# A change to a kernel

A Trainium2 kernel in raw Bass. Each change is traced through the code before it is run; then its result is given, and at the end why.

## The inputs

From the reference program:

~~~python
kernel_name = 'mk_flamingo_gated_d2_seqx_r4_e16a57'
~~~

The reference program's inputs, by name, type and shape:

~~~text
x: float32 [4, 1024, 256]
ctx_1024: float32 [4, 64, 256]
mask_Bx1x1xS2_bf1: bool [4, 1, 1, 64]
g_xattn: float32 [2]
g_ffn: float32 [2]
L0_xattn_Wq: float32 [256, 256]
L0_xattn_Wk: float32 [256, 256]
L0_xattn_Wv: float32 [256, 256]
L0_xattn_Wo: float32 [256, 256]
L0_ffn_input_ids: int32 [2, 128]
L0_ffn_gate_w: float32 [16, 256]
L0_ffn_gate_b: float32 [16]
L0_ffn_w13: float32 [16, 256, 256]
L0_ffn_w2: float32 [16, 256, 128]
L0_ffn_w13_s: float32 [256, 256]
L0_ffn_w2_s: float32 [256, 128]
L1_xattn_Wq: float32 [256, 256]
L1_xattn_Wkv: float32 [256, 512]
L1_xattn_Wout: float32 [256, 256]
L1_xattn_bout: float32 [256]
L1_ffn_weight: float32 [256, 256]
L1_ffn_ln_gamma: float32 [256]
L1_ffn_ln_beta: float32 [256]
~~~

## The kernel

This version passes the check below. Parts that the changes do not touch are left out, as marked.

~~~python
from contextlib import ExitStack
import concourse.bass as bass
from concourse import mybir
import numpy as np
ACT = mybir.ActivationFunctionType
ALU = mybir.AluOpType
AX = mybir.AxisListType
F32, F16, BF16 = mybir.dt.float32, mybir.dt.float16, mybir.dt.bfloat16
U8, U32 = mybir.dt.uint8, mybir.dt.uint32
RADD = bass.bass_isa.ReduceOp.add
RMAX = bass.bass_isa.ReduceOp.max
P = 128
B, L, D = 4, 1024, 256
CTX = 64
H, DH = 16, 16
KH = D // P
NT = B * L // P
CH = 512
TC = CH // P
E = 16
NE = E + 1
# ... lines 22 to 24 left out
WS = 64.0
# ... lines 26 to 30 left out
PARTS = 3
# ... lines 32 to 41 left out
class Ring:
# ... lines 43 to 49 left out
    def bank(self, name):
        return self.first + self.names.index(name) % RING
    def full(self, c, name):
        return c * len(self.names) + self.full_before + self.names.index(name) + 1
# ... lines 54 to 57 left out
    def free(self, c, name):
# ... lines 59 to 67 left out
class Order:
    def __init__(self, eng, sem, base):
        self.eng, self.sem, self.base, self.n = eng, sem, base, 0
    def mark(self, ins):
        self.n += 1
        ins.then_inc(self.sem, 1)
    def wait(self):
        self.eng.wait_ge(self.sem, self.base + self.n)
    def hold(self, tick):
        hold(self.eng, self.sem, self.base + self.n, tick)
def flamingo(nc, x, ctxT, mask, g_xattn, g_ffn, wqT0, wkT0, wvT0, woT0, gwT, gb, w13T, w2T, w13sT, w2sT,
# ... lines 79 to 82 left out
    with ExitStack() as ctx:
        def sb(name, shape, dt):
            return ctx.enter_context(nc.sbuf_tensor(name, shape, dt))
        ps = ctx.enter_context(nc.psum_tensor("ps", [P, 8, 512], F32))
        x_sb = sb("x_sb", [P, NT, D], F32)
        region0 = sb("region0", [P, NT * D], F32)
# ... lines 89 to 92 left out
        def view(region, name, shape, dt):
            size = 1
            for s in shape[1:]:
                size *= s
            words = size * mybir.dt.size(dt) // 4
            off = at.get(region.name, 0)
            at[region.name] = off + words
            assert off + words <= region.shape[1], (name, off + words)
            v = region[0:shape[0], off:off + words]
            if dt != F32:
                v = v.bitcast(dt)
            if len(shape) > 2:
                names = "abcd"[:len(shape) - 1]
                v = v.rearrange(f"p ({' '.join(names)}) -> p {' '.join(names)}",
                                **dict(zip(names[1:], shape[2:])))
            return v
# ... lines 109 to 113 left out
        identb = sb("identb", [P, P], BF16)
# ... lines 115 to 127 left out
        LN_MARKS = 2
        def ln_vector(eng, order, c, eps, s_var, s_rstd, s_xn, free=None):
            for j in range(TC):
                ins = eng.bn_stats(stats[:, j, :], tile_of(c * TC + j))
            order.mark(ins)
            order.hold(s_tick)
            for j in range(TC):
                ins = eng.bn_aggr(mv[:, j, :], stats[:, j, :])
            order.mark(ins)
            order.wait()
            eng.tensor_scalar(ve[:], mv[:, :, 1], eps, None, ALU.add).then_inc(s_var, 1)
            eng.wait_ge(s_rstd, c + 1)
            if free:
                eng.wait_ge(*free)
            for j in range(TC):
                eng.tensor_scalar(xn[:, j, :], tile_of(c * TC + j), mv[:, j, 0:1], rstd[:, j:j + 1],
                                  ALU.subtract, ALU.mult).then_inc(s_xn, 1)
# ... lines 145 to 147 left out
        class Pe:
# ... lines 149 to 151 left out
            def slot(self, name):
                return ps[:, self.ring.bank(name), :]
# ... lines 154 to 159 left out
            def full(self, ins):
                ins.then_inc(self.full_sem, 1)
# ... lines 162 to 170 left out
        def credit(ins, sem, n=1):
            ins.then_inc(sem, n)
# ... lines 173 to 177 left out
        w13h = view(region2, "w13h", [P, NE, KH * D], F16)
        w13l = view(region2, "w13l", [P, NE, KH * D], F16)
        w2h = view(region2, "w2h", [P, NE, D], F16)
        w2l = view(region2, "w2l", [P, NE, D], F16)
# ... lines 182 to 187 left out
        kT_sb = view(small, "kT", [P, KH, B * CTX], F32)
        bd = view(small, "bd", [P, 8], F32)
        mrow = view(small, "mrow", [P, B * CTX // 4], F32).bitcast(U8)
# ... lines 191 to 203 stand in the diff
                for dst, src in ((ctxT_sb, ctxT), (wkT_sb, wkT0), (wvT_sb, wvT0), (wqT_sb, wqT0), (woT_sb, woT0),
# ... lines 205 to 218 stand in the diff
                act.dma_start(tg[:, 0:2], g_xattn.partition_broadcast(P)).then_inc(s_gate, 16)
                act.dma_start(tg[:, 2:4], g_ffn.partition_broadcast(P)).then_inc(s_gate, 16)
# ... lines 221 to 225 left out
                for c in range(2 * B):
                    act.dma_start(x_sb[:, c * TC:(c + 1) * TC, :],
# ... lines 228 to 237 stand in the diff
                nc.gpsimd.memset(ident[:], 0.0).then_inc(s_pself, 1)
                nc.gpsimd.memset(identb[:], 0.0).then_inc(s_pself, 1)
                nc.gpsimd.memset(bd[:], 1.0).then_inc(s_pself, 1)
                nc.gpsimd.memset(vbd[:], 0.0).then_inc(s_pself, 1)
                nc.gpsimd.memset(onesb[:], 1.0)
                nc.gpsimd.memset(half[:], -0.5).then_inc(s_pself, 1)
                pool.wait_ge(s_pself, 5)
                for m in (ident, identb):
                    nc.gpsimd.affine_select(out=m[:], in_=m[:], compare_op=ALU.not_equal, fill=1.0, base=0,
                                            pattern=[[-1, P]], channel_multiplier=1)
                nc.gpsimd.affine_select(out=bd[:], in_=bd[:], compare_op=ALU.is_ge, fill=0.0, base=0,
                                        pattern=[[-DH, 8]], channel_multiplier=1).then_inc(s_pself, 1)
                pool.wait_ge(s_pself, 6)
                nc.gpsimd.affine_select(out=bd[:], in_=bd[:], compare_op=ALU.is_ge, fill=0.0, base=DH - 1,
                                        pattern=[[DH, 8]], channel_multiplier=-1).then_inc(s_const, 1)
            @block.tensor
            def _(pe):
                pe.wait_ge(s_in, 7 * 16)
                for m in range(KH):
                    for kh in range(KH):
                        ins = nc.tensor.matmul(ps[:, m, 0:B * CTX], wkT_sb[:, kh, m * P:(m + 1) * P],
                                               ctxT_sb[:, kh, :], start=kh == 0, stop=kh == KH - 1)
                    ins.then_inc(s_kT, 1)
                for b in range(B):
                    for dup in range(2):
                        for kh in range(KH):
                            ins = nc.tensor.matmul(ps[64 * dup:64 * dup + CTX, 2 + b, 0:D],
                                                   ctxT_sb[:, kh, b * CTX:(b + 1) * CTX], wvT_sb[:, kh, :],
                                                   start=kh == 0, stop=kh == KH - 1)
                    ins.then_inc(s_v, 1)
            @block.vector
            def _(dve):
# ... lines 270 to 282 left out
                dve.wait_ge(s_kT, KH)
# ... lines 284 to 286 left out
                for m in range(KH):
                    for j in range(8):
                        nc.vector.tensor_scalar(kbd[:, m, :, j * CTX:(j + 1) * CTX],
                                                kT_sb[:, m, :].rearrange("p (b k) -> p b k", b=B),
                                                bd[:, j:j + 1], None, ALU.mult)
                dve.wait_ge(s_v, B)
                for b in range(B):
                    for dup in range(2):
                        r = slice(64 * dup, 64 * dup + CTX)
# ... lines 296 to 308 stand in the diff
        oT = view(small, "oT", [P, KH, CH], F32)
        vcur = view(small, "vcur", [P, H // 2 * 32], F32)
# ... lines 311 to 313 left out
        junk = view(small, "junk", [P, 4], F32)
        with ExitStack() as sc:
            def sem(name):
                return sc.enter_context(nc.semaphore("a_" + name))
# ... lines 318 to 321 left out
            ring = Ring(queries + rest, before=(4, 4, 0))
            ring_last = Ring(rest, before=(4 + (CHUNKS - 1) * 16, 4 + (CHUNKS - 1) * OF_ACT, (CHUNKS - 1) * OF_DVE))
            s_full, s_act, s_dve = sem("bank_full"), sem("act_moved"), sem("dve_moved")
# ... lines 325 to 331 stand in the diff
                        body(b * 2 + h, h, b, b + h, True)
                body(CHUNKS - 2, 0, B - 1, B - 1, False)
            @block.gpsimd
            def _(pool):
                def normalise(c):
                    for j in range(TC):
                        pool.wait_ge(s_rsum, c * TC + j + 1)
                        pr = prob[:, j, :].rearrange("p (h k) -> p h k", k=CTX)
                        nc.gpsimd.tensor_tensor(pr, pr, rsum[:, j, :].unsqueeze(2).to_broadcast([P, H, CTX]),
                                                ALU.mult).then_inc(s_prob, 1)
                def body(c, h, b, b_next, more):
                    if h == 0:
                        pool.wait_ge(s_act, c * OF_ACT + 4 + CREDIT)
                        nc.gpsimd.tensor_copy(vcur[:], vbd[:, bass.ds(b, 1), :].rearrange("p a n -> p (a n)")).then_inc(s_vcur, 1)
                    if more:
                        ln_pool(nc.gpsimd, c + 2, s_var, s_rstd)
                    normalise(c + 1)
                ln_pool(nc.gpsimd, 0, s_var, s_rstd)
                ln_pool(nc.gpsimd, 1, s_var, s_rstd)
                normalise(0)
                chunks(pool, body)
# ... lines 353 to 358 stand in the diff
                def move_queries(rg, c):
# ... lines 360 to 363 left out
                def exp(c, j):
                    act.wait_ge(s_shift, c * TC + j + 1 + 2)
                    nc.scalar.activation(prob[:, j, :], prob[:, j, :], ACT.Exp, scale=SCALE).then_inc(s_exp, 1)
# ... lines 367 to 369 left out
                def move_outputs(rg, c):
                    for k in range(KH):
# ... lines 372 to 377 stand in the diff
                    for j in range(1, TC):
                        exp(c + 1, j)
# ... lines 380 to 392 stand in the diff
                    dve.wait_ge(s_scores, c * TC + j + 1)
                    order.mark(nc.vector.tensor_reduce(nmx[:, j, :], s3, AX.X, ALU.max, negate=True))
# ... lines 395 to 404 left out
                def add(rg, period, c):
                    for k in range(2):
                        dve.wait_ge(s_full, rg.full(period, f"o{k}"))
                        xt = x_sb[:, bass.ds(c * TC + 2 * k, 2), :].rearrange("p t d -> p (t d)")
                        nc.vector.scalar_tensor_tensor(out=xt, in0=ps[:, rg.bank(f"o{k}"), :], scalar=tg[:, 0:1],
                                                       in1=xt, op0=ALU.mult, op1=ALU.add).then_inc(s_dve, 1)
# ... lines 411 to 418 left out
                FIRST, EACH = 2 * LN_MARKS + 2 * TC, LN_MARKS + 2 * TC
                def body(c, h, b, b_next, more):
# ... lines 421 to 433 stand in the diff
                sems = (s_full, s_act, s_dve)
                pe_first, pe, pe_last = (Pe(nc.tensor, rg, sems) for rg in (ring_first, ring, ring_last))
                def queries_of(pe, period, c):
                    for kh in range(KH):
                        pe.wait_free(period, f"x{kh}")
                        for j in range(TC):
                            if kh == 0:
                                eng.wait_ge(s_xn, c * TC + j + 1)
# ... lines 442 to 520 left out
        cT = view(region1, "cT", [P, 2 * CH], BF16)
# ... lines 522 to 536 left out
        chosen = view(small, "chosen", [P, E], F32)
        comb = view(small, "comb", [P, E], F32)
        crest = view(small, "crest", [P, E], F32)
        csum = view(small, "csum", [P, 2], F32)
        cparts = view(small, "cparts", [P, PARTS * E], BF16)
        junk = view(small, "junk", [P, 4], F32)
        CB = 2
        xT_ps = ps[:, 3, 0:D].rearrange("p (k n) -> p k n", k=KH)
        lg_ps = ps[:, 3, D:D + E]
        ct_ps = ps[0:PARTS * E, 3, D + 2 * E:D + 2 * E + P // 2].bitcast(BF16)
        with ExitStack() as sc:
            def sem(name):
                return sc.enter_context(nc.semaphore("e_" + name))
# ... lines 550 to 567 stand in the diff
            @block.sync
            def _(sp):
                sp.dma_start(gw_sb[:], gwT.rearrange("(k p) n -> p k n", p=P)).then_inc(s_in, 16)
                sp.dma_start(gbb[:], gb.partition_broadcast(P)).then_inc(s_in, 16)
                sp.wait_ge(s_in, 32)
            @block.gpsimd
            def _(pool):
# ... lines 575 to 579 left out
                nc.gpsimd.memset(cT[:], 0.0).then_inc(s_const, 1)
                for part in range(PARTS):
                    pool.wait_ge(s_const, 3 + part)
                    nc.gpsimd.affine_select(out=selE[:], in_=selE[:], compare_op=ALU.not_equal, fill=1.0, base=-E * part,
                                            pattern=[[-1, E], [0, P]], channel_multiplier=1).then_inc(s_const, 1)
                with pool.Fori(0, NT) as f:
                    pool.wait_ge(s_var, f + 1)
                    nc.gpsimd.tensor_tensor(rstd[:, 0:1], ve[:, 0:1], half[:, 0:1], ALU.pow).then_inc(s_rstd, 1)
                    pool.wait_ge(s_nlg, f + 1)
                    nc.gpsimd.tensor_tensor(eg[:], euler[:], nlg[:], ALU.pow).then_inc(s_exp, 1)
            @block.scalar
            def _(act):
                act.wait_ge(s_const, 6)
                credit(nc.scalar.activation(junk[:, 1:2], half[:, 0:1], ACT.Copy), s_cT, 1)
                def high(f):
                    act.wait_ge(s_xT, f + 1)
                    nc.scalar.activation(xh[:, :, slot(f)], xT_ps, ACT.Copy).then_inc(s_xh, 1)
                def move_comb(f):
                    act.wait_ge(s_ct, f + 1)
                    nc.scalar.activation(cT[0:PARTS * E, slot(f)], ct_ps, ACT.Copy).then_inc(s_cT, 1)
# ... lines 600 to 608 stand in the diff
                        f, k = (c + 1) * TC + t, PER * t + 1
                        silu(c, k, 1)
                        if route:
                            high(f)
# ... lines 613 to 618 left out
            def _(dve):
                credit(nc.vector.memset(junk[:, 3:4], 0.0), s_yread, 1)
                credit(nc.vector.memset(junk[:, 2:3], 0.0), s_t, 1)
                dve.wait_ge(s_in, 32)
                dve.wait_ge(s_const, 6)
                nc.vector.tensor_scalar(gwh[:], gw_sb[:], WS, None, ALU.mult).then_inc(s_gw, 1)
                dve.wait_ge(s_gw, 1)
# ... lines 626 to 632 stand in the diff
                    order.wait()
                    nc.vector.tensor_scalar(ve[:, 0:1], mv[:, 0, 1:2], 1e-5, None, ALU.add).then_inc(s_var, 1)
                    dve.wait_ge(s_rstd, f + 1)
                    nc.vector.tensor_scalar(xn[:, 0, :], tile_of(f), mv[:, 0, 0:1], rstd[:, 0:1],
                                            ALU.subtract, ALU.mult).then_inc(s_xn, 1)
                def low(f):
                    dve.wait_ge(s_xh, f + 1)
                    nc.vector.tensor_tensor(xl[:, :, slot(f)], xT_ps, xh[:, :, slot(f)], ALU.subtract).then_inc(s_xl, 1)
                def negate(f):
# ... lines 642 to 648 stand in the diff
                    dve.wait_ge(s_exp, f + 1)
                    step(nc.vector.tensor_scalar(e1[:], eg[:], 1.0, None, ALU.add))
# ... lines 651 to 656 left out
                    step(nc.vector.tensor_copy(idxf[:], idx[:]))
                    step(nc.vector.tensor_tensor(eq[:], iota[:].unsqueeze(1).to_broadcast([P, TOPK, E]),
# ... lines 659 to 665 stand in the diff
                    step(nc.vector.tensor_reduce(chosen[:], eq[:].rearrange("p r e -> p e r"), AX.X, ALU.add))
                    step(nc.vector.tensor_tensor(comb[:], chosen[:], sg[:], ALU.mult))
                    step(nc.vector.tensor_reduce(csum[:, 0:1], comb[:], AX.X, ALU.add))
                    step(nc.vector.reciprocal(csum[:, 1:2], csum[:, 0:1]))
                    step(nc.vector.tensor_scalar(comb[:], comb[:], csum[:, 1:2], ROUTE_SCALE, ALU.mult, ALU.mult))
                    step(nc.vector.tensor_copy(cparts[:, 0:E], comb[:]))
                    step(nc.vector.tensor_tensor(crest[:], comb[:], cparts[:, 0:E], ALU.subtract))
# ... lines 673 to 679 stand in the diff
                    t = s_buf[:, par, :]
                    if not (isinstance(k, int) and k == 0):
                        t = t_buf[:, par, :]
                        nc.vector.tensor_tensor(t, ps[:, CB, :], s_buf[:, par, :], ALU.mult).then_inc(s_t, 1)
                        dve.wait_ge(s_t, c * E + k + 1)
                    order.mark(nc.vector.scalar_tensor_tensor(out=h_buf[:, par, :], in0=ps[:, 5 + 2 * par, :],
                                                              scalar=1.0 / WS, in1=t, op0=ALU.mult, op1=ALU.mult))
                    order.wait()
# ... lines 688 to 699 stand in the diff
                        f, k = (c + 1) * TC + t, PER * t + 1
                        for i, beside in enumerate(((norm,), (low, negate), (choose,), (weigh,))):
# ... lines 702 to 705 left out
                    xt = x_sb[:, bass.ds(c * TC, TC), :].rearrange("p t d -> p (t d)")
                    nc.vector.scalar_tensor_tensor(out=xt, in0=ps[:, 0:2, :].rearrange("p a n -> p (a n)"), scalar=tgw[:, 0:1],
                                                   in1=xt, op0=ALU.mult, op1=ALU.add).then_inc(s_yread, 1)
                chunks(dve, tile, chunk)
            @block.tensor
            def _(pe):
# ... lines 712 to 718 stand in the diff
                    ins.then_inc(s_xT, 1)
                def logits(f):
                    pe.wait_ge(s_xl, f + 1)
                    n = 0
                    for kh in range(KH):
                        for xt, wt in ((xh, gwh), (xh, gwl), (xl, gwh)):
                            ins = nc.tensor.matmul(lg_ps, xt[:, kh, slot(f)], wt[:, kh, :], start=n == 0, stop=n == 5)
                            n += 1
                    ins.then_inc(s_lg, 1)
                def comb_transposed(f):
                    hold(pe, s_cp, f + 1, s_tick)
                    nc.tensor.transpose(ct_ps, cparts[:], identb[:]).then_inc(s_ct, 1)
                def gate_up(c, k, par):
                    def w(t, kh, half_):
                        return t[:, bass.ds(k, 1), kh * D + half_ * P:kh * D + half_ * P + P].rearrange("p a n -> p (a n)")
                    cols = bass.ds((c % 2) * CH, CH)
                    for half_ in range(2):
                        o = ps[:, 4 + 2 * par + half_, :]
                        n = 0
                        for kh in range(KH):
                            for wt, xt in ((w13h, xh), (w13h, xl), (w13l, xh)):
                                ins = nc.tensor.matmul(o, w(wt, kh, half_), xt[:, kh, cols], start=n == 0, stop=n == 5)
                                n += 1
                    if not (isinstance(k, int) and k == 0):
                        pe.wait_ge(s_t, c * E + k)
# ... lines 744 to 746 left out
                def down(c, k, par, last=False):
                    pe.wait_ge(s_h, c * NE + k + 1)
                    for j in range(TC):
                        o = ps[:, j // 2, (j % 2) * D:(j % 2 + 1) * D]
                        for n, (ht, wt) in enumerate(((hh, w2h), (hh, w2l), (hl, w2h))):
                            ins = nc.tensor.matmul(o, ht[:, par, j * P:(j + 1) * P],
                                                   wt[:, bass.ds(k, 1), :].rearrange("p a n -> p (a n)"),
# ... lines 754 to 763 stand in the diff
                    pe.wait_ge(s_yread, c + 1)
                    for a in range(2):
                        nc.tensor.matmul(ps[:, a, :], onesb[:], zeros[:], start=True, stop=False, skip_group_check=True)
                    with pe.Fori(0, TC) as t:
                        f, k = (c + 1) * TC + t, PER * t + 1
                        for i in range(PER):
                            gate_up(c, k + i, (1 + i) % 2)
                            if i == 1 and route:
# ... lines 772 to 777 stand in the diff
                    down(c, E, 0, last=True).then_inc(s_y, 1)
                chunks(pe, tile, chunk)
        reset(region1, region2, small)
        qp = view(region1, "qp", [P, PARTS, KH, L], BF16)
        kp = view(region1, "kp", [P, PARTS, KH, KEYS], BF16)
# ... lines 783 to 789 left out
        junk = view(small, "junk", [P, 4], F32)
        KCH = ((0, CH), (CH, CH), (2 * CH, CTX))
        VT = ((0, 2), (2, 2), (4, 2), (6, 1), (7, 1), (8, 1))
        with ExitStack() as sc:
            def sem(name):
                return sc.enter_context(nc.semaphore("r_" + name))
            QN = [f"q{m}{h}" for h in range(2) for m in range(KH)]
            KN = [f"k{m}{n}" for n in range(3) for m in range(KH)]
            ring = Ring([(f"x{k}{h}", "act") for h in range(2) for k in range(KH)] + [(n, "dve") for n in QN + KN] +
                        [(f"v{n}", "act") for n in range(len(VT))])
            N_ACT, N_SPLIT = 4 + len(VT), len(QN + KN)
            s_full, s_act, s_dve = sem("bank_full"), sem("act_moved"), sem("dve_moved")
            s_var, s_rstd, s_xn = sem("var"), sem("rstd"), sem("xn")
            s_in, s_ctx, s_const, s_self = sem("in"), sem("ctx"), sem("const"), sem("self")
            s_high, s_parts, s_stored = sem("high"), sem("parts"), sem("stored")
            SELF = 2 * LN_MARKS + N_SPLIT
            STORES = 2 * 2 * PARTS + NG
            block = sc.enter_context(nc.Block())
# ... lines 808 to 828 left out
            def _(pool):
                credit(nc.gpsimd.memset(junk[:, 0:1], 0.0), s_stored, 1)
                nc.gpsimd.memset(vs[:, KT - 1], 0.0).then_inc(s_const, 1)
                pool.wait_ge(s_const, 1)
                nc.gpsimd.memset(vs[:, :, :, DH:32], 1.0).then_inc(s_const, 1)
                with pool.Fori(0, 2 * B) as c:
                    ln_pool(nc.gpsimd, c, s_var, s_rstd)
            @block.scalar
            def _(act):
                credit(nc.scalar.activation(junk[:, 1:2], half[:, 0:1], ACT.Copy), s_act, CREDIT)
                act.wait_ge(s_const, 2)
                with act.Fori(0, B) as b:
# ... lines 841 to 846 left out
                    for name in QN + KN:
                        m, n = int(name[1]), int(name[2])
                        off, size = KCH[n]
                        act.wait_ge(s_full, ring.full(b, name))
                        nc.scalar.activation((qp if name[0] == "q" else kp)[:, 0, m, off:off + size],
                                             ps[:, ring.bank(name), 0:size], ACT.Copy).then_inc(s_high, 1)
                    for n, (t0, nt) in enumerate(VT):
                        rows = P if t0 < KT - 1 else KEYS - (KT - 1) * P
                        act.wait_ge(s_full, ring.full(b, f"v{n}"))
                        nc.scalar.activation(vs[0:rows, t0:t0 + nt, :, 0:DH],
                                             ps[0:rows, ring.bank(f"v{n}"), 0:nt * D].rearrange("p (t h d) -> p t h d", t=nt, d=DH),
                                             ACT.Copy).then_inc(s_act, 1)
# ... lines 859 to 869 stand in the diff
                        parts = (qp if name[0] == "q" else kp)[:, :, m, off:off + size]
                        dve.wait_ge(s_high, b * N_SPLIT + i + 1)
                        nc.vector.tensor_tensor(rest[:, i % 2, 0:size], ps[:, ring.bank(name), 0:size], parts[:, 0],
                                                ALU.subtract).then_inc(s_dve, 1)
                        dve.wait_ge(s_dve, ring.moved(b, name)[1])
                        order.mark(nc.vector.tensor_copy(parts[:, 1], rest[:, i % 2, 0:size]))
# ... lines 876 to 882 stand in the diff
                eng.wait_ge(s_in, 3 * 16)
                with eng.Fori(0, B) as b:
                    for h in range(2):
                        for k in range(KH):
                            name = f"x{k}{h}"
                            pe.wait_free(b, name)
                            for j in range(TC):
                                if k == 0:
                                    eng.wait_ge(s_xn, (b * 2 + h) * TC + j + 1)
                                ins = nc.tensor.transpose(pe.slot(name)[:, j * P:(j + 1) * P], xn[:, j, k * P:(k + 1) * P], ident[:])
                            pe.full(ins)
                    pe.wait_moved(b, "x11")
# ... lines 895 to 931 left out
        mparts = view(small, "mparts", [P, L // P, PARTS * G], BF16)
        rc = view(small, "rc", [P, 2, TC * G], F32)
        junk = view(small, "junk", [P, 4], F32)
# ... lines 935 to 941 stand in the diff
            if n * G <= CH:
# ... lines 943 to 989 left out
        with ExitStack() as sc:
            def sem(name):
                return sc.enter_context(nc.semaphore("c_" + name))
            s_load = [sem(f"load{i}") for i in range(NBUF)]
            s_const, s_self = sem("const"), sem("self")
            s_sfull, s_sread = sem("s_full"), sem("s_read")
# ... lines 996 to 998 left out
            SELF = 6
            block = sc.enter_context(nc.Block())
# ... lines 1001 to 1008 left out
            def _(sp):
                def load(v, buf):
                    for slot in range(6):
                        r = slice(slot * DH, (slot + 1) * DH)
                        for dst, dram, part in ((qa, q_parts, Q_SLOTS[slot]), (ka, k_parts, K_SLOTS[slot])):
                            src = dram.rearrange("b k a c r n -> (b k a) c r n")[bass.ds(v, 1), part]
                            sp.dma_start(dst[r, buf], src.rearrange("x (h d) n -> d (x h) n", d=DH)).then_inc(s_load[buf], 16)
                    sp.dma_start(vg[:, buf], v_parts[bass.ds(v, 1)].rearrange("x p n -> p (x n)")).then_inc(s_load[buf], 16)
# ... lines 1017 to 1059 left out
            def _(act):
# ... lines 1061 to 1065 left out
                def body(u, r, i):
                    for n, (k, h0) in enumerate(t_list):
# ... lines 1068 to 1075 left out
                        if nq > CH // 2:
                            src, dst = ps[0:rows, b0:b0 + 2, 0:nq], pT[0:rows, k % 2, h0:h0 + 2, 0:nq]
                        else:
                            src = ps[0:rows, b0:b0 + 2, :].rearrange("p a (h n) -> p (a h) n", h=2)[:, :, 0:nq]
                            dst = pT[0:rows, k % 2, :, 0:nq]
# ... lines 1081 to 1084 left out
            def _(dve):
                credit(nc.vector.memset(junk[:, 2:3], 0.0), s_sread, FREE)
                nc.vector.memset(ka[STACK:MR], 1.0).then_inc(s_const, 1)
                def consume(base, marks, items, u, first=N_FIRST):
                    order = Order(dve, s_self, marks)
                    n = 0
                    for kind, i in items:
                        if kind not in RINGED:
                            continue
                        bank = ps[:, S_BANKS[(n + first) % FREE], :]
# ... lines 1095 to 1131 left out
            def _(pe):
                def run(items, base, u, buf, third, nxt, first=N_FIRST):
                    n = 0
                    for kind, i in items:
                        if kind in RINGED:
                            bank = ps[:, S_BANKS[(n + first) % FREE], :]
# ... lines 1138 to 1211 left out
        junk = view(small, "junk", [P, 4], F32)
        with ExitStack() as sc:
            def sem(name):
                return sc.enter_context(nc.semaphore("o_" + name))
# ... lines 1216 to 1219 left out
            ring = Ring(products(0) + products(1), before=(4, 2, 2))
            ring_last = Ring(products(0) + [("y0", "act"), ("y1", "act")], previous=["dve", "dve", "act", "act"],
                             before=(4 + (B - 1) * 12, 2 + (B - 1) * 8, 2 + (B - 1) * 4))
            s_full, s_act, s_dve = sem("bank_full"), sem("act_moved"), sem("dve_moved")
            s_var, s_rstd, s_xn = sem("var"), sem("rstd"), sem("xn")
            s_self, s_onc = sem("self"), sem("onc")
            block = sc.enter_context(nc.Block())
# ... lines 1227 to 1232 left out
            def _(pool):
                with pool.Fori(0, CHUNKS) as c:
                    ln_pool(nc.gpsimd, c, s_var, s_rstd)
            @block.scalar
            def _(act):
# ... lines 1238 to 1245 left out
                def move_x(rg, period, names, c):
                    for k, name in enumerate(names):
                        act.wait_ge(s_full, rg.full(period, name))
                        nc.scalar.activation(xgT[:, k, bass.ds(c * CH, CH)], ps[:, rg.bank(name), :], ACT.Identity,
                                             scale=gambet[:, 0, k:k + 1], bias=gambet[:, 1, k:k + 1]).then_inc(s_act, 1)
# ... lines 1251 to 1261 left out
            def _(dve):
# ... lines 1263 to 1276 left out
                def body(rg, period, h, c, more):
                    add(rg, period, h, c + 1)
                    ln_vector(nc.vector, Order(dve, s_self, (c + 1) * LN_MARKS), c + 1, 1e-3, s_var, s_rstd, s_xn,
                              free=(s_full, rg.full(period, f"x1{h}")))
# ... lines 1281 to 1304 left out
                def transposes(rg, period, names, c):
                    pe = sides[rg]
                    for k, name in enumerate(names):
                        pe.wait_free(period, name)
                        for j in range(TC):
                            if k == 0:
                                eng.wait_ge(s_xn, c * TC + j + 1)
                            ins = nc.tensor.transpose(pe.slot(name)[:, j * P:(j + 1) * P], xn[:, j, k * P:(k + 1) * P], ident[:])
                        pe.full(ins)
# ... lines 1314 to 1322 left out
        with ExitStack() as sc:
            def sem(name):
                return sc.enter_context(nc.semaphore("f_" + name))
            s_self, s_part, s_all, s_xq, s_y, s_added, s_out = (sem("self"), sem("part"), sem("all"), sem("xq"), sem("y"),
                                                                sem("added"), sem("out"))
            block = sc.enter_context(nc.Block())
            @block.gpsimd
            def _(pool):
                pool.wait_ge(s_part, 1)
                nc.gpsimd.partition_all_reduce(sc1[:, 2:3], sc1[:, 0:1], P, RMAX).then_inc(s_all, 1)
                nc.gpsimd.partition_all_reduce(sc1[:, 3:4], sc1[:, 1:2], P, RADD).then_inc(s_all, 1)
# ... lines 1334 to 1376 left out
            def _(pe):
                pe.wait_ge(s_part, 2)
                with pe.Fori(0, B) as b:
                    for h in range(2):
                        c = b * 2 + h
                        pe.wait_ge(s_xq, c + 1)
                        for j in range(TC):
                            for kh in range(KH):
                                ins = nc.tensor.matmul(ps[:, 2 * h + j // 2, (j % 2) * D:(j % 2 + 1) * D],
                                                       xq[:, h, kh, j * P:(j + 1) * P], wf_sb[:, kh, :],
                                                       start=kh == 0, stop=kh == KH - 1)
                        ins.then_inc(s_y, 1)
            @block.sync
            def _(sp):
                with sp.Fori(0, 2 * B) as c:
                    sp.wait_ge(s_added, c + 1)
                    sp.dma_start(out[bass.ds(c * CH, CH), :].rearrange("(t p) d -> p t d", p=P),
                                 x_sb[:, bass.ds(c * TC, TC), :]).then_inc(s_out, 16)
                sp.wait_ge(s_out, 2 * B * 16)
# ... lines 1396 to 1402 left out
    ins = {
        "x": a["x"].reshape(B * L, D),
        "ctxT": t(a["ctx_1024"].reshape(B * CTX, D)),
        "mask": a["mask_Bx1x1xS2_bf1"].reshape(B, CTX).view(np.uint8),
        "g_xattn": a["g_xattn"], "g_ffn": a["g_ffn"],
        "wqT0": t(a["L0_xattn_Wq"]), "wkT0": t(a["L0_xattn_Wk"]), "wvT0": t(a["L0_xattn_Wv"]), "woT0": t(a["L0_xattn_Wo"]),
# ... lines 1409 to 1424 left out
~~~

## The check

Each version is built for the chip and then run in the instruction-level simulator with its race detector on. The run must end, and the outputs must be finite and agree with the reference within bounds. A version can fail by a data race, a semaphore race, a deadlock, NaN or inf, wrong values, a read of memory that it has not written, or a refusal by the build. The simulator fills memory that was never written with NaN and refuses most reads of bytes that still belong to an earlier tile.

## Change 1, to the kernel above

~~~diff
--- before.py
+++ after.py
@@ -191,13 +191,14 @@
         mneg = view(small, "mneg", [P, B * CTX], F32)
         maskb = sb("maskb", [P, B, 512], BF16)
         onesb = sb("onesb", [P, P], BF16)
-        stage = view(region0, "stage", [P, 2, 3 * D], F32)
+        STAGES = 4
+        stage = view(region0, "stage", [P, STAGES + 1, 3 * D], F32)
         with ExitStack() as sc:
             def sem(name):
                 return sc.enter_context(nc.semaphore("p_" + name))
             s_in, s_x, s_gate, s_out = sem("in"), sem("x"), sem("gate"), sem("out")
             s_const, s_self, s_pself = sem("const"), sem("self"), sem("pself")
-            s_kT, s_v, s_stage, s_staged, s_hi = sem("kT"), sem("v"), [sem("stage0"), sem("stage1")], sem("staged"), sem("hi")
+            s_kT, s_v = sem("kT"), sem("v")
             block = sc.enter_context(nc.Block())
             @block.sync
             def _(sp):
@@ -205,14 +206,6 @@
                                  (wf_sb[:], wf)):
                     sp.dma_start(dst, src.rearrange("(k p) n -> p k n", p=P)).then_inc(s_in, 16)
                 sp.dma_start(mrow[0:1, :], mask.rearrange("b s -> (b s)").unsqueeze(0)).then_inc(s_in, 16)
-                for k in range(NE):
-                    if k >= 2:
-                        sp.wait_ge(s_staged, k - 1)
-                    w13 = w13sT if k == 0 else w13T[:, k - 1, :]
-                    w2 = w2sT if k == 0 else w2T[:, k - 1, :]
-                    sp.dma_start(stage[:, k % 2, 0:2 * D].rearrange("p (k n) -> p k n", k=KH),
-                                 w13.rearrange("(k p) n -> p k n", p=P)).then_inc(s_stage[k % 2], 16)
-                    sp.dma_start(stage[:, k % 2, 2 * D:3 * D], w2).then_inc(s_stage[k % 2], 16)
                 sp.wait_ge(s_in, 7 * 16)
             @block.scalar
             def _(act):
@@ -228,10 +221,6 @@
                                   x[c * CH:(c + 1) * CH, :].rearrange("(t p) d -> p t d", p=P)).then_inc(s_x, 16)
                 act.wait_ge(s_gate, 5 * 16)
                 nc.scalar.activation(tg[:], tg[:], ACT.Tanh).then_inc(s_gate, 1)
-                for k in range(NE):
-                    act.wait_ge(s_stage[k % 2], 32 * (k // 2 + 1))
-                    nc.scalar.activation(w13h[:, k, :], stage[:, k % 2, 0:2 * D], ACT.Copy, scale=WS)
-                    nc.scalar.activation(w2h[:, k, :], stage[:, k % 2, 2 * D:3 * D], ACT.Copy, scale=WS).then_inc(s_hi, 1)
                 act.wait_ge(s_x, 2 * B * 16)
             @block.gpsimd
             def _(pool):
@@ -296,13 +285,6 @@
                         nc.vector.tensor_copy(
                             vbd[r, b, :].rearrange("p (a c) -> p a c", c=32)[:, :, dup * DH:(dup + 1) * DH],
                             ps[r, 2 + b, 0:D].rearrange("p (a c) -> p a c", c=32)[:, :, dup * DH:(dup + 1) * DH])
-                for k in range(NE):
-                    dve.wait_ge(s_hi, k + 1)
-                    nc.vector.scalar_tensor_tensor(out=w13l[:, k, :], in0=stage[:, k % 2, 0:2 * D], scalar=WS,
-                                                   in1=w13h[:, k, :], op0=ALU.mult, op1=ALU.subtract)
-                    nc.vector.scalar_tensor_tensor(out=w2l[:, k, :], in0=stage[:, k % 2, 2 * D:3 * D], scalar=WS,
-                                                   in1=w2h[:, k, :], op0=ALU.mult,
-                                                   op1=ALU.subtract).then_inc(s_staged, 1)
         at["small"] = small_base
         xnT = view(small, "xnT", [P, KH, CH], F32)
         qT = view(small, "qT", [P, KH, CH], F32)
@@ -325,7 +307,26 @@
             s_var, s_rstd, s_xn = sem("var"), sem("rstd"), sem("xn")
             s_scores, s_shift, s_exp, s_rsum, s_prob = (sem("scores"), sem("shifted"), sem("exp"), sem("rsum"), sem("prob"))
             s_self, s_vcur = sem("self"), sem("vcur")
+            s_stage, s_high, s_staged = [sem(f"stage{i}") for i in range(STAGES + 1)], sem("high"), sem("staged")
             block = sc.enter_context(nc.Block())
+            def experts_beside(h, b):
+                return [(b * STAGES + 2 * h + i + 1, 2 * h + i, b + 1) for i in range(2)]
+            SHARED = (0, STAGES, 1)
+            def packed(t, k):
+                return t[:, bass.ds(k, 1), :].rearrange("p a n -> p (a n)")
+            @block.sync
+            def _(sp):
+                def load(at_, w13, w2):
+                    sp.dma_start(stage[:, at_, 0:2 * D].rearrange("p (k n) -> p k n", k=KH),
+                                 w13.rearrange("(k p) n -> p k n", p=P)).then_inc(s_stage[at_], 16)
+                    sp.dma_start(stage[:, at_, 2 * D:3 * D], w2).then_inc(s_stage[at_], 16)
+                load(STAGES, w13sT, w2sT)
+                with sp.Fori(0, E // STAGES) as b:
+                    for at_ in range(STAGES):
+                        e = b * STAGES + at_
+                        sp.wait_ge(s_staged, e + 1)
+                        load(at_, w13T[:, bass.ds(e, 1), :].rearrange("p a n -> p (a n)"),
+                             w2T[:, bass.ds(e, 1), :].rearrange("p a n -> p (a n)"))
             def chunks(eng, body):
                 with eng.Fori(0, B - 1) as b:
                     for h in range(2):
@@ -353,6 +354,10 @@
             @block.scalar
             def _(act):
                 credit(nc.scalar.activation(junk[:, 1:2], half[:, 0:1], ACT.Copy), s_act, CREDIT)
+                def high(k, at_, n):
+                    act.wait_ge(s_stage[at_], n * 32)
+                    nc.scalar.activation(packed(w13h, k), stage[:, at_, 0:2 * D], ACT.Copy, scale=WS)
+                    nc.scalar.activation(packed(w2h, k), stage[:, at_, 2 * D:3 * D], ACT.Copy, scale=WS).then_inc(s_high, 1)
                 def move(rg, c, name, dst):
                     act.wait_ge(s_full, rg.full(c, name))
                     nc.scalar.activation(dst, ps[:, rg.bank(name), :], ACT.Copy).then_inc(s_act, 1)
@@ -372,6 +377,8 @@
                         move(rg, c, f"oT{k}", oT[:, k, :])
                 def body(c, h, b, b_next, more):
                     move_queries(ring, c)
+                    for expert in experts_beside(h, b):
+                        high(*expert)
                     move_probs(ring, c)
                     exp(c + 1, 0)
                     move_outputs(ring, c)
@@ -380,13 +387,26 @@
                 move_queries(ring_first, 0)
                 for j in range(TC):
                     exp(0, j)
+                high(*SHARED)
                 chunks(act, body)
+                for expert in experts_beside(1, B - 1):
+                    high(*expert)
                 move_probs(ring_last, 0)
                 move_outputs(ring_last, 0)
             @block.vector
             def _(dve):
                 credit(nc.vector.memset(junk[:, 2:3], 0.0), s_dve, CREDIT)
                 credit(nc.vector.memset(junk[:, 3:4], 0.0), s_shift, 2)
+                credit(nc.vector.memset(junk[:, 0:1], 0.0), s_staged, STAGES)
+                def low(k, signal=True):
+                    at_ = k[1]
+                    dve.wait_ge(s_high, k[0] + 1)
+                    nc.vector.scalar_tensor_tensor(out=packed(w13l, k[0]), in0=stage[:, at_, 0:2 * D], scalar=WS,
+                                                   in1=packed(w13h, k[0]), op0=ALU.mult, op1=ALU.subtract)
+                    ins = nc.vector.scalar_tensor_tensor(out=packed(w2l, k[0]), in0=stage[:, at_, 2 * D:3 * D], scalar=WS,
+                                                         in1=packed(w2h, k[0]), op0=ALU.mult, op1=ALU.subtract)
+                    if signal:
+                        ins.then_inc(s_staged, 1)
                 def shift(c, j, order):
                     bank = 2 * (j % 2)
                     s3 = ps[:, bank:bank + 2, :].rearrange("p a (h k) -> p (a h) k", k=CTX)
@@ -421,13 +441,18 @@
                     order = Order(dve, s_self, c * EACH + FIRST)
                     if more:
                         ln_vector(nc.vector, order, c + 2, 1e-5, s_var, s_rstd, s_xn, free=(s_full, ring.full(c, "x1")))
+                    for expert in experts_beside(h, b):
+                        low(expert)
                     softmax(c + 1, order, lambda: add(ring, c, c))
                 order = Order(dve, s_self, 0)
                 ln_vector(nc.vector, order, 0, 1e-5, s_var, s_rstd, s_xn)
                 ln_vector(nc.vector, order, 1, 1e-5, s_var, s_rstd, s_xn, free=(s_full, ring_first.full(0, "x1")))
                 softmax(0, order, lambda: None)
                 assert order.n == FIRST
+                low(SHARED, signal=False)
                 chunks(dve, body)
+                for expert in experts_beside(1, B - 1):
+                    low(expert)
                 add(ring_last, 0, CHUNKS - 1)
             @block.tensor
             def _(eng):
@@ -550,18 +575,20 @@
             s_in, s_const, s_gw = sem("in"), sem("const"), sem("gate_weights")
             s_var, s_rstd, s_xn, s_xT, s_xh, s_xl = sem("var"), sem("rstd"), sem("xn"), sem("xT"), sem("xh"), sem("xl")
             s_lg, s_nlg, s_exp, s_cp = sem("logits"), sem("neg_logits"), sem("exp"), sem("cparts")
-            s_ct, s_cT, s_front = sem("comb_transposed"), sem("cT"), sem("front_self")
+            s_ct, s_cT, s_norm, s_front = sem("comb_transposed"), sem("cT"), sem("norm_self"), sem("front_self")
             s_gu, s_silu, s_t, s_h, s_self = sem("gate_up"), sem("silu"), sem("t"), sem("h"), sem("self")
             s_y, s_yread = sem("y"), sem("y_read")
-            FRONT, CHOOSE = 17, 7
+            FRONT, CHOOSE = 15, 7
             block = sc.enter_context(nc.Block())
             CHUNKS = 2 * B
             PER = NE // TC
             def slot(f):
                 return bass.ds((f % (2 * TC)) * P, P)
             def chunks(eng, tile, chunk):
-                with eng.Fori(0, TC) as t:
-                    tile(t)
+                tile(0, True, False)
+                with eng.Fori(1, TC) as t:
+                    tile(t, True, True)
+                tile(TC, False, True)
                 with eng.Fori(0, CHUNKS - 1) as c:
                     chunk(c, True)
                 chunk(CHUNKS - 1, False)
@@ -600,9 +627,11 @@
                 def silu(c, k, par):
                     act.wait_ge(s_gu, c * NE + k + 1)
                     nc.scalar.activation(s_buf[:, par, :], ps[:, 4 + 2 * par, :], ACT.Silu, scale=1.0 / WS).then_inc(s_silu, 1)
-                def tile(f):
-                    high(f)
-                    move_comb(f)
+                def tile(f, begins, finishes):
+                    if begins:
+                        high(f)
+                    if finishes:
+                        move_comb(f - 1)
                 def chunk(c, route):
                     silu(c, 0, 0)
                     with act.Fori(0, TC) as t:
@@ -626,7 +655,7 @@
                 nc.vector.scalar_tensor_tensor(out=gwl[:], in0=gw_sb[:], scalar=WS, in1=gwh[:], op0=ALU.mult,
                                                op1=ALU.subtract).then_inc(s_gw, 1)
                 def norm(f):
-                    order = Order(dve, s_front, f * FRONT)
+                    order = Order(dve, s_norm, f * 2)
                     order.mark(nc.vector.bn_stats(stats[:, 0, :], tile_of(f)))
                     order.hold(s_tick)
                     order.mark(nc.vector.bn_aggr(mv[:, 0, :], stats[:, 0, :]))
@@ -642,7 +671,7 @@
                     dve.wait_ge(s_lg, f + 1)
                     nc.vector.tensor_scalar(nlg[:], lg_ps, -1.0 / WS, None, ALU.mult).then_inc(s_nlg, 1)
                 def choose(f):
-                    order = Order(dve, s_front, f * FRONT + 2)
+                    order = Order(dve, s_front, f * FRONT)
                     def step(ins):
                         order.mark(ins)
                         order.wait()
@@ -659,7 +688,7 @@
                                                  idxf[:, 0:TOPK].unsqueeze(2).to_broadcast([P, TOPK, E]), ALU.is_equal))
                     assert order.n == CHOOSE, order.n
                 def weigh(f):
-                    order = Order(dve, s_front, f * FRONT + 2 + CHOOSE)
+                    order = Order(dve, s_front, f * FRONT + CHOOSE)
                     def step(ins):
                         order.mark(ins)
                         order.wait()
@@ -673,7 +702,7 @@
                     step(nc.vector.tensor_copy(cparts[:, E:2 * E], crest[:]))
                     nc.vector.tensor_tensor(cparts[:, 2 * E:3 * E], crest[:], cparts[:, E:2 * E],
                                             ALU.subtract).then_inc(s_cp, 1)
-                    assert order.n + 2 + CHOOSE == FRONT, order.n
+                    assert order.n + CHOOSE == FRONT, order.n
                 def hidden(c, k, par):
                     order = Order(dve, s_self, (c * NE + k) * 2)
                     dve.wait_ge(s_silu, c * NE + k + 1)
@@ -688,12 +717,15 @@
                     order.mark(nc.vector.tensor_copy(hh[:, par, :], h_buf[:, par, :]))
                     order.wait()
                     nc.vector.tensor_tensor(hl[:, par, :], h_buf[:, par, :], hh[:, par, :], ALU.subtract).then_inc(s_h, 1)
-                def tile(f):
-                    norm(f)
-                    low(f)
-                    negate(f)
-                    choose(f)
-                    weigh(f)
+                def tile(f, begins, finishes):
+                    if begins:
+                        norm(f)
+                    if finishes:
+                        choose(f - 1)
+                        weigh(f - 1)
+                    if begins:
+                        low(f)
+                        negate(f)
                 def chunk(c, route):
                     hidden(c, 0, 0)
                     with dve.Fori(0, TC) as t:
@@ -712,7 +744,6 @@
                 pe.wait_ge(s_gw, 2)
                 pe.wait_ge(s_const, 6)
                 def transposes(f):
-                    pe.wait_ge(s_cT, f + 1)
                     pe.wait_ge(s_xn, f + 1)
                     for kh in range(KH):
                         ins = nc.tensor.transpose(xT_ps[:, kh, :], xn[:, 0, kh * P:(kh + 1) * P], ident[:])
@@ -754,10 +785,13 @@
                                                    start=False, stop=last and n == 2 and j % 2 == 1,
                                                    skip_group_check=True)
                     return ins
-                def tile(f):
-                    transposes(f)
-                    logits(f)
-                    comb_transposed(f)
+                def tile(f, begins, finishes):
+                    if begins:
+                        transposes(f)
+                    if finishes:
+                        comb_transposed(f - 1)
+                    if begins:
+                        logits(f)
                 def chunk(c, route):
                     pe.wait_ge(s_cT, (c + 1) * TC + 1)
                     gate_up(c, 0, 0)
@@ -772,6 +806,7 @@
                                 logits(f)
                             down(c, k + i - 1, i % 2)
                             if i == 0 and route:
+                                pe.wait_ge(s_cT, f + 1)
                                 transposes(f)
                             if i == PER - 1 and route:
                                 comb_transposed(f)
@@ -859,11 +894,11 @@
             @block.vector
             def _(dve):
                 credit(nc.vector.memset(junk[:, 2:3], 0.0), s_dve, CREDIT)
-                with dve.Fori(0, B) as b:
-                    order = Order(dve, s_self, b * SELF)
-                    for h in range(2):
-                        ln_vector(nc.vector, order, b * 2 + h, 1e-5, s_var, s_rstd, s_xn,
-                                  free=(s_full, ring.full(b, "x10")) if h else None)
+                def batch(b, more):
+                    order = Order(dve, s_self, b * SELF + LN_MARKS)
+                    ln_vector(nc.vector, order, b * 2 + 1, 1e-5, s_var, s_rstd, s_xn, free=(s_full, ring.full(b, "x10")))
+                    if more:
+                        ln_vector(nc.vector, order, b * 2 + 2, 1e-5, s_var, s_rstd, s_xn, free=(s_full, ring.full(b, "x11")))
                     for i, name in enumerate(QN + KN):
                         m, n = int(name[1]), int(name[2])
                         off, size = KCH[n]
@@ -876,7 +911,11 @@
                         order.wait()
                         nc.vector.tensor_tensor(parts[:, 2], rest[:, i % 2, 0:size], parts[:, 1],
                                                 ALU.subtract).then_inc(s_parts, 1)
-                    assert order.n == SELF
+                    assert not more or order.n == SELF
+                ln_vector(nc.vector, Order(dve, s_self, 0), 0, 1e-5, s_var, s_rstd, s_xn)
+                with dve.Fori(0, B - 1) as b:
+                    batch(b, True)
+                batch(B - 1, False)
             @block.tensor
             def _(eng):
                 pe = Pe(nc.tensor, ring, (s_full, s_act, s_dve))
@@ -935,7 +974,7 @@
         S_BANKS, O_BANK = (0, 1, 6), 7
         FREE = len(S_BANKS)
         MR = STACK + PARTS
-        S_SHARE, MT_SHARE = 0.84, 0.88
+        S_SHARE, MT_SHARE = 0.86, 0.94
         s_list = []
         for qt in range(L // P):
             n = CTX + qt * P
~~~

### Trace

1. Hunks in order.
- Setup: `stage` grows from 2 to 5 slots of 768 words in `region0`. The expert-weight loop leaves sync, scalar and vector, along with `s_stage`, `s_staged` and `s_hi`.
- Attention phase: adds `s_stage[0..4]`, `s_high`, `s_staged`, `experts_beside`, a sync loader, `high` on ScalarE, `low` on VectorE, and a credit write to `junk[:, 0:1]`.
- Expert phase: adds `s_norm`; `FRONT` goes 17 to 15; `tile(f, begins, finishes)` is pipelined on ScalarE, VectorE and TensorE; the `s_cT` wait moves from `transposes` to `chunk`.
- r_ phase: the LayerNorm of the next batch's first chunk moves earlier.
- c_ phase: two share constants change.

2. Space. `stage` is 5*768 = 3840 words and `region0` has 32*256 = 8192. The other views of `region0` are in lines left out, so no total can be formed. An overflow would meet the assert in `view`; no printed line shows one.

3. Stage slots. Is a slot reloaded too early? Sync waits `s_staged >= e + 1`, and the credit gives 4. Experts 0 to 3 need 1 to 4 and go at once. Expert 4 needs 5, which is `low` of k=1, the old user of slot 0. Expert 15 needs 16 = 4+12, where the twelfth signal is k=12, i.e. expert 11, again slot 3. `low` waits `s_high >= k + 1`, so ScalarE's reads of the slot are finished too. The shared expert uses slot 4 and sends no signal, so the count stays right. For expert e, `n*32` with n = b+1 needs both DMAs of every load of that slot, and the next load cannot be in flight yet. Closed by `sp.wait_ge(s_staged, e + 1)`.

4. Coverage of k. Loop b=0: h=0 gives k=1,2 and h=1 gives 3,4. b=2 ends at k=12. `body(CHUNKS - 2, 0, B - 1, ...)` gives 13,14, the tail gives 15,16, and `SHARED` gives 0. All 17 are written. On `junk`, ScalarE uses column 1 and VectorE 2, 3 and now 0; the printed Pool code writes none.

5. Could attention deadlock? In body c ScalarE runs `move_queries` before `high`; VectorE runs `ln_vector(c+2)`, then `low`, then `softmax(c+1)`. `high` needs slots freed two bodies earlier. `move_queries` needs normalised rows from VectorE's previous body. `move_probs` needs `normalise(c)`, done by Pool in its previous body. No cycle appears. `low` makes no marks, so `EACH` holds.

6. Counts in the expert front. `norm` makes 2 marks on `s_norm` from base `f * 2`. `choose` makes 7, and `weigh` has 8 `step` calls: chosen, comb, csum, reciprocal, scale, copy, crest, copy. 7+8 = 15 = `FRONT`. `chunks` runs tile(0,T,F), t=1..3 with both flags, then tile(4,F,T). Chunk 0 waits `s_cT >= 5`, one credit and four moves. Counts agree.

7. Bank 3 holds all of `xT_ps = ps[:, 3, 0:D]`, `lg_ps` and `ct_ps`. With the old tile, everything was serial: transposes, high, low, logits, negate, choose, weigh, comb_transposed, move_comb, with the next transposes behind `pe.wait_ge(s_cT, f + 1)`. That wait is gone from the tile path. What replaces it?

8. Take tile 1.
- VectorE: `norm(1)`, `choose(0)`, `weigh(0)` (its last op raises `s_cp` to 1), then `low(1)`, which waits only `s_xh >= 2`.
- ScalarE: `high(1)` needs `s_xT >= 2`, and TensorE's `transposes(1)` comes before `comb_transposed(0)`. So `s_xh` = 2 can be there during the long `choose`/`weigh` chain.
- TensorE: `comb_transposed(0)` is released by `s_cp >= 1` and writes `ct_ps`, bank 3, partitions 0-47.

Is `low(1)`, which reads `xT_ps` in bank 3 on all partitions, ordered with that transpose? It waits neither `s_ct` nor anything raised after it. Both are released at the same point, the end of `weigh(0)`. `hold` has its body left out, but it acts on TensorE's side with `s_cp` and `s_tick`; no printed wait has VectorE's progress past `weigh` as its target. The Trainium skill's PSUM page says a TensorE write and a VectorE read in the same bank and quadrant at once raise a collision even at disjoint columns. This pair is unordered.

9. Next pair: `move_comb(0)` on ScalarE reads `ct_ps` once `s_ct` = 1, while TensorE's `logits(1)` writes `lg_ps` in bank 3 once `s_xl` = 2. `low(1)` needs only `high(1)`, which precedes `move_comb(0)` on ScalarE. Nothing orders these two either.

10. Is there a pair on the very same bytes? Tile 2: `comb_transposed(1)` rewrites `ct_ps`. Before it on TensorE come `transposes(2)`, behind `s_xn >= 3`, and `logits(1)`. Its own wait is `s_cp >= 2`, from `weigh(1)`. Back from there: `negate(1)`, `s_lg`, `logits(1)`, `low(1)`, `s_xh >= 2`, `high(1)`, and that is before `move_comb(0)`. Pool's `s_rstd` and `s_exp` chains touch no ScalarE increment after `move_comb(0)` in the printed lines. The first signal ScalarE gives after `move_comb(0)`, besides `s_cT`, is `s_xh` = 3 from `high(2)`, met only by `low(2)`, which follows `weigh(1)`. So the read by `move_comb(0)` and the write by `comb_transposed(1)` have no order; time usually separates them, but no semaphore does. Middle trip 3 repeats this. In `chunk` the moved `pe.wait_ge(s_cT, f + 1)` still covers the routing; `tile` has no such line.

11. `cparts`: `weigh(1)` overwrites it after `negate(1)`, whose `s_lg` comes after `comb_transposed(0)` in TensorE's program order; matmuls complete in order. That one is closed.

12. r_ phase. `batch` marks 2 + 2 + 10 = 14 = `SELF`, with base `b*SELF + 2` after the first LayerNorm's 2. `xn` for 2b+2 is written only after `x11` is full. Its PE transposes need `xn` of 2b+1, written just before. No cycle. The last batch makes 12 marks, and the assert allows it.

13. c_ phase: the share constants change lists whose building is left out; no fault can be traced in them.

14. Weighing. The staging move is consistent. The front pipeline leaves bank 3 shared by engines with no ordering: first `low(1)` against `comb_transposed(0)`, released together on practically every schedule, then `move_comb` against `logits`, then the `ct_ps` overwrite. Values would probably stay right, and the run should end. The forecast is a data race of the PSUM bank kind in the first pipelined tiles.

Verdict before the run: it fails with a data race (chance of passing: 13 in 100).

### Result

The version failed with a data race.

~~~text
PsumBankConflict: PSUM bank conflict (core 0): PE WRITE(ps) and the earlier DVE READ(ps) both use PSUM bank 3, partitions 0-31, and nothing orders them: the earlier instruction is DVE instruction #354 and engine PE is only synchronized with DVE instructions through #353.
Prior Instruction I-2121 : DVE TensorTensor out=[dt.float16@region1_set:R[DVE_tmp_2134][[27136, 128], [1024, 2], [1, 128]]] in=[dt.float32@ps_set+1536:[[4096, 128], [1, 256]], dt.float16@region1_set:R[DVE_tmp_2128][[27136, 128], [1024, 2], [1, 128]]] op=AluOpType.subtract  update:S[e_xl]++1
Current Instruction I-2547 :  PE Matmult out=[dt.bfloat16@ps_set+3648:[[8192, 48], [1, 128]]] in=[dt.bfloat16@identb_set:[[128, 128], [1, 128]], dt.bfloat16@small_set+660:[[13312, 128], [1, 48]]] start_tensor_calc=True stop_tensor_calc=True is_transpose=True tile_size=(128, 64) tile_position=(0, 0)  update:S[e_comb_transposed]++1
~~~

## Trying a fix

Step 8 found it: DVE #354 is `low(f)`, raising `e_xl`, and I-2547 is `comb_transposed(f - 1)`, whose `s_cp` wait covers DVE only through #353. TensorE must wait `s_xl` there; steps 9 and 10 also need `s_cT` before `logits`.

~~~diff
--- before.py
+++ after.py
@@ -789,7 +789,9 @@
                     if begins:
                         transposes(f)
+                        pe.wait_ge(s_xl, f + 1)
                     if finishes:
                         comb_transposed(f - 1)
                     if begins:
+                        pe.wait_ge(s_cT, f + 1)
                         logits(f)
                 def chunk(c, route):
~~~

`comb_transposed(f - 1)` now follows `low(f)` and, through `s_xh`, `high(f)`. `logits(f)` follows `move_comb(f - 1)`, since one credit plus f moves gives `f + 1`; tile 0 needs only the credit. `negate(f)` and the next `comb_transposed(f)` inherit that order. `low(f)` needs `high(f)`, which precedes the move on ScalarE, so no wait cycle appears. The r_ and c_ changes had perhaps not been reached; left-out lines there remain the main risk. Chance of passing: 84 in 100.

The patched version passed the check.

The run bears out that `pe.wait_ge(s_xl, f + 1)` and `pe.wait_ge(s_cT, f + 1)` order bank 3 in `tile`; the patched version was not run on a chip. It cures the fault, and the pairs of steps 9 and 10, but gives up some overlap: `comb_transposed(f - 1)` follows `low(f)`, and `logits(f)` follows `move_comb(f - 1)`. `choose` and `weigh` may still run beside `transposes` and `high`. The other hunks passed together; no run tested one alone, and the two added waits were not run apart.

## Why change 1 failed

The deciding rule is the one that step 8 takes from the Trainium skill's PSUM page: two engines must be kept apart by bank and quadrant, even at disjoint columns. There an overlap raises a hardware error, and a colliding read mostly gets wrong data.

Before the change, `comb_transposed(f - 1)` preceded `transposes(f)` on TensorE, and `low(f)` followed those transposes through `s_xT` and `s_xh`; `pe.wait_ge(s_cT, f + 1)` also held them behind `move_comb(f - 1)`. The change puts `transposes(f)` first and drops that wait from `tile`, so `low(f)` may run beside `comb_transposed(f - 1)`. A chip would be exposed whenever the accesses overlap.

The trace in hindsight. The forecast was right; step 8 decided it and named the reported pair. One phrase there is false as written: "no printed wait has VectorE's progress past `weigh` as its target". `pe.wait_ge(s_xl, f + 1)` in `logits` does, but stands after `comb_transposed(f - 1)`, so the finding holds. The message settles the doubt about the left-out body of `hold`: it gives no order with `low`. The space sum in step 2 and the share constants in step 13 rested on left-out lines; the pass of the patched version, with both unchanged, shows no fault in them. The second faults of steps 9 and 10 follow from the code but were not reported; in the patched version the added `s_cT` wait before `logits` closes both. The recounted sums, 15 and 14 marks, agree.

To carry over. When a serial chain over one PSUM bank is software-pipelined, recheck each cross-engine pair on that bank by bank and quadrant: an increment does not cover a read that stands after it, two instructions swapped on one engine no longer give the order that they gave, and a removed wait may have guarded reuse.
